# Gated delta-rule attention layer followed by a top-2 mixture of experts

A Trainium2 kernel in raw Bass, and a series of changes to it. Each change is traced through the code, then its result is given.

The kernel runs in phases: `build_gates` computes the decay and beta gates, `build_heads` computes the chunked attention, and `build_moe` computes the output projection, the layer norms and the experts. `build_heads` walks 4 head groups by 4 token blocks, each block holding 4 chunks of 128 tokens, with a `Fori` over the first three groups and an unrolled last group. All five engines run the same ordered list of steps, and while one block is processed the projections of the next one are made. Buffers such as `raw`, `acc`, `o`, `oT` and `fin` come in pairs. The order between instructions is written by hand with semaphores, whose thresholds mostly come from `count` and `cnt`.

## The inputs

The reference program's inputs, by name, type and shape:

~~~text
L0_attn_hidden_states: float32 [1, 2048, 512]
L0_attn_W_qkv: float32 [512, 6144]
L0_attn_conv_w: float32 [6144, 1, 4]
L0_attn_W_z: float32 [512, 2048]
L0_attn_W_b: float32 [512, 16]
L0_attn_W_a: float32 [512, 16]
L0_attn_dt_bias: float32 [16]
L0_attn_A_log: float32 [16]
L0_attn_norm_weight: float32 [128]
L0_attn_W_out: float32 [2048, 512]
L0_ffn_w_gate_router: float32 [8, 512]
L0_ffn_w_gate_proj: float32 [8, 192, 512]
L0_ffn_w_up_proj: float32 [8, 192, 512]
L0_ffn_w_down_proj: float32 [8, 512, 192]
~~~

## The kernel

This version passes the check below. Parts that the changes do not touch are left out, as marked.

~~~python
import numpy as np
import concourse.bass as bass
import concourse.mybir as mybir
from concourse.alu_op_type import AluOpType as ALU
F32 = mybir.dt.float32
ACT = mybir.ActivationFunctionType
AX = mybir.AxisListType
P = 128
T, D = 2048, 512
H, HG = 16, 4
NG = H // HG
BT = 512
NB = T // BT
NC = BT // P
KD = D // P
NQ = 5
Q_G, Q_BETA, Q_EG, Q_TAIL, Q_TOT = range(NQ)
TAPS = 4
NCONV = 3 * HG
NTILE = 4 * HG
LEVELS = (16, 32, 64)
SB = 16
E_, FF = 8, 192
FT = E_ * FF // P
EPS = 1e-6
LN_EPS = 1e-5
NTT = T // P
def count(g, tb, per, k=0):
    return g * (NB * per) + (tb * per + k)
def even(ap, lv):
    return ap.rearrange("p (n two l) -> p n two l", two=2, l=lv)[:, :, 0, :]
def odd(ap, lv):
    return ap.rearrange("p (n two l) -> p n two l", two=2, l=lv)[:, :, 1, :]
def over_cols(ap, n):
    return ap.unsqueeze(2).to_broadcast([P, ap.shape[1], n])
def over_heads(ap, m):
    return ap.unsqueeze(1).to_broadcast([P, m, ap.shape[1]])
def stage_steps(more):
# ... lines 39 to 85 left out
def build(nc, xT, x_tok, w_qkvz, w_ba, conv_w, dt_b, a_log, norm_w, w_out, w_r, w_gate, w_up,
          w_down, m_le, m_gt, m_ones, m_id, m_lv, m_pow, m_eye, m_tri, out):
    oT_d = nc.dram_tensor("oT_d", [NTT, P, H, P], F32).ap()
    ub_d = nc.dram_tensor("ub_d", [P, SB, SB], F32).ap()
    zb_d = nc.dram_tensor("zb_d", [2, P, SB, SB], F32).ap()
    names = [0]
    def sem(name):
        return nc.alloc_semaphore(name)
    from contextlib import ExitStack
    with ExitStack() as keep:
        gates = keep.enter_context(nc.sbuf_tensor("gates", [P, NG * NB, NQ, NC * HG], F32))
        mle = keep.enter_context(nc.sbuf_tensor("mle", [P, P], F32))
        mgt = keep.enter_context(nc.sbuf_tensor("mgt", [P, P], F32))
        ident = keep.enter_context(nc.sbuf_tensor("ident", [P, P], F32))
        bank = [keep.enter_context(nc.psum_tensor(f"bank{i}", [P, 512], F32)) for i in range(8)]
# ... lines 101 to 109 left out
def build_gates(nc, ctx, sem, bank, gates, mle, mgt, ident, xT, w_ba, dt_b, a_log, m_le, m_gt,
                m_ones, m_id):
    def sb(name, shape):
        return ctx.enter_context(nc.sbuf_tensor(name, shape, F32))
    N = NTT * H
# ... lines 115 to 133 left out
    def by_group(src, g):
        return src[:, :, g * HG:(g + 1) * HG].rearrange("p (t c) h -> p t c h", c=NC)
    with nc.Block() as block:
        @block.sync
        def _(sp_):
            for t, s in ((wba[:, :, :], w_ba), (dtb[:, :], dt_b), (alog[:, :], a_log),
                         (mle[:, :], m_le), (mgt[:, :], m_gt), (ones[:, :], m_ones),
                         (ident[:, :], m_id)):
                sp_.dma_start(t, s).then_inc(s_const, 16)
            for b in range(NB):
                sp_.dma_start(xs[:, b, :, :], xT[b]).then_inc(s_x[b], 16)
        @block.tensor
        def _(pe):
            ab = bank[0][:, :].rearrange("p (n c) -> p n c", c=2 * H)
            pe.wait_ge(s_const, 7 * 16)
            for n in range(NTT):
                b, c = divmod(n, NC)
                if c == 0:
                    pe.wait_ge(s_x[b], 16)
                for k in range(KD):
                    last = nc.tensor.matmul(ab[:, n, :], xs[:, b, k, c * P:(c + 1) * P],
                                            wba[:, k, :], start=k == 0, stop=k == KD - 1)
            last.then_inc(s_ab, 1)
            pe.wait_ge(s_v, 7)
            rhs = gg[:, :, :].rearrange("p n h -> p (n h)")
            nc.tensor.matmul(bank[1][:, 0:N], mle[:, :], rhs, start=True, stop=True)
            nc.tensor.matmul(bank[2][:, 0:N], mgt[:, :], rhs, start=True, stop=True)
            nc.tensor.matmul(bank[3][:, 0:N], ones[:, :], rhs, start=True, stop=True).then_inc(s_sum, 1)
        @block.scalar
        def _(act):
            ab = bank[0][:, :].rearrange("p (n c) -> p n c", c=2 * H)
            act.wait_ge(s_ab, 1)
            nc.scalar.activation(beta[:, :, :], ab[:, :, 0:H], ACT.Sigmoid).then_inc(s_beta, 1)
            nc.scalar.activation(ea[:, :], alog[:, :], ACT.Exp).then_inc(s_a, 1)
            act.wait_ge(s_v, 3)
            nc.scalar.activation(ex[:, :, :], absl[:, :, :], ACT.Exp, scale=-1.0).then_inc(s_a, 1)
            act.wait_ge(s_v, 4)
            nc.scalar.activation(lg[:, :, :], ex1[:, :, :], ACT.Ln).then_inc(s_a, 1)
            act.wait_ge(s_sum, 1)
            for q, b in ((Q_EG, 1), (Q_TAIL, 2), (Q_TOT, 3)):
                v = bank[b][:, 0:N].rearrange("p (n h) -> p n h", h=H)
                for g in range(NG):
                    nc.scalar.activation(gv[:, g, :, q, :, :], by_group(v, g), ACT.Exp).then_inc(s_end, 1)
            act.wait_ge(s_end, 3 * NG)
        @block.vector
        def _(dve):
            ab = bank[0][:, :].rearrange("p (n c) -> p n c", c=2 * H)
            dve.wait_ge(s_beta, 1)
            nc.vector.tensor_tensor(lin[:, :, :], ab[:, :, H:2 * H], over_heads(dtb[:, :], NTT),
                                    ALU.add).then_inc(s_v, 1)
            dve.wait_ge(s_v, 1)
            nc.vector.tensor_scalar(neg[:, :, :], lin[:, :, :], -1.0, None, ALU.mult).then_inc(s_v, 1)
            dve.wait_ge(s_v, 2)
            nc.vector.tensor_tensor(absl[:, :, :], lin[:, :, :], neg[:, :, :], ALU.max).then_inc(s_v, 1)
            dve.wait_ge(s_a, 2)
            nc.vector.tensor_scalar(ex1[:, :, :], ex[:, :, :], 1.0, None, ALU.add).then_inc(s_v, 1)
            nc.vector.tensor_scalar(relu[:, :, :], lin[:, :, :], 0.0, None, ALU.max).then_inc(s_v, 1)
            dve.wait_ge(s_a, 3)
            dve.wait_ge(s_v, 5)
            nc.vector.tensor_tensor(sp[:, :, :], relu[:, :, :], lg[:, :, :], ALU.add).then_inc(s_v, 1)
            dve.wait_ge(s_v, 6)
            nc.vector.scalar_tensor_tensor(gg[:, :, :], sp[:, :, :], -1.0, over_heads(ea[:, :], NTT),
                                           ALU.mult, ALU.mult).then_inc(s_v, 1)
            dve.wait_ge(s_v, 7)
            for g in range(NG):
                nc.vector.tensor_copy(gv[:, g, :, Q_G, :, :], by_group(gg, g))
                nc.vector.tensor_copy(gv[:, g, :, Q_BETA, :, :], by_group(beta, g)).then_inc(s_v, 1)
            dve.wait_ge(s_v, 7 + NG)
def build_heads(nc, ctx, sem, bank, gates, mle, mgt, ident, xT, w_qkvz, conv_w, norm_w, m_lv,
                m_pow, m_eye, oT_d, ub_d, zb_d):
    def sb(name, shape):
        return ctx.enter_context(nc.sbuf_tensor(name, shape, F32))
    W = sb("W", [P, 4, KD, 512])
# ... lines 207 to 216 left out
    UP = sb("UP", [P, NC, HG, 2, P])
    kd = sb("kd", [P, NC, HG, P])
    vh = sb("vh", [P, NC, HG, P])
    Z = sb("Z", [P, NC * HG, P])
    ZT = sb("ZT", [P, NC * HG, P])
    WL = [sb(f"WL{lv}", [P, HG, P]) for lv in LEVELS]
    E = sb("E", [P, NC, HG * P])
# ... lines 224 to 238 left out
    nw = sb("nw", [P, 1])
    d_const = sem("h_const")
    d_w = [sem(f"h_dw{j}") for j in range(4)]
    d_x = [sem(f"h_dx{j}") for j in range(2)]
    d_gat, d_ub, d_zd, d_zs = (sem("h_" + n) for n in ("gathered", "ub_in", "zb_out", "z_scat"))
    d_st = [sem(f"h_st{j}") for j in range(2)]
    pe_p, pe_seg, pe_kq, pe_v, pe_gram, pe_w, pe_z, pe_ks, pe_qs, pe_y, pe_ky, pe_py, pe_ot = (
        sem("pe_" + n) for n in ("p", "seg", "kq", "v", "gram", "w", "z", "ks", "qs", "y", "ky",
                                 "py", "ot"))
    a_p, a_silu, a_z, a_exp, a_sq, a_qs, a_y, a_sq2, a_ot = (
        sem("a_" + n) for n in ("p", "silu", "z", "exp", "sq", "qs", "y", "sq2", "ot"))
    v_init, v_gs, v_cw, v_hin, v_t1, v_t2, v_conv, v_red, v_n2, v_rk, v_a, v_kts, v_kd, v_vh, v_up = (
        sem("v_" + n) for n in ("init", "gs", "cw", "hin", "tap1", "tap2", "conv", "red", "n2",
                                "rk", "a", "kts", "kd", "vh", "up"))
    v_bm, v_base, v_zt, v_w, v_z, v_s0, v_s, v_r, v_o, v_ssq = (
        sem("v_" + n) for n in ("bm", "base", "zt", "w", "z", "s0", "s", "r", "o", "ssq"))
    p_zero, p_gm, p_pw, p_rq, p_rqs, p_am, p_e2, p_sd, p_u, p_f, p_un = (
        sem("p_" + n) for n in ("zero", "gm", "pw", "rq", "rqs", "am", "e2", "sd", "u", "f", "un"))
    def proj(pe, g, tb, p_par, t, k, first):
        if k == 0:
            if t % 4 == 0:
                pe.wait_ge(d_w[t // 4], g * 16 + 16)
            if t == 0:
                pe.wait_ge(d_x[tb % 2], g * 32 + (tb // 2) * 16 + 16)
            if not (first and t < 2):
                pe.wait_ge(a_p, count(g, tb, NTILE, t - 1))
        b = bank[t % 2]
        if t < NCONV:
# ... lines 267 to 272 left out
        if k == KD - 1:
            mm.then_inc(pe_p, 1)
    def act_proj(act, g, tb, par, t, first, st=None):
        act.wait_ge(pe_p, count(g, tb, NTILE, t + 1))
        b = bank[t % 2]
        if t < NCONV:
            if t == 0 and tb == 0:
                act.wait_ge(v_cw, g + 1)
            if not (first and t < 2):
                act.wait_ge(v_conv, count(g, tb, NCONV, t - 1))
                act.wait_ge(a_silu, count(g, tb, NCONV, t - 1))
            nc.scalar.copy(raw[t % 2][:, TAPS - 1:], b[:, :])
            nc.scalar.activation(acc[t % 2][:, :], b[:, :], ACT.Copy,
                                 scale=cw[:, t * TAPS + 3:t * TAPS + 4]).then_inc(a_p, 1)
        if 1 <= t <= NCONV:
            u = t - 1
            act.wait_ge(v_conv, count(g, tb, NCONV, u + 1))
            if st is not None and u == 0:
                act.wait_ge(pe_qs, count(*st, NC))
            if st is not None and u == 2 * HG:
                act.wait_ge(pe_v, count(*st, NC, NC))
            dst = qk[par][:, u, :] if u < 2 * HG else vT[:, u - 2 * HG, :]
            nc.scalar.activation(dst, acc[u % 2][:, :], ACT.Silu).then_inc(a_silu, 1)
        if t >= NCONV:
            c = t - NCONV
            if st is not None:
                act.wait_ge(p_u, count(*st, NC, c + 1))
            nc.scalar.activation(zs[:, c, :], b[:, :], ACT.Silu).then_inc(a_p, 1)
    def dve_proj(dve, g, tb, t):
        if t >= NCONV:
            return
        n = count(g, tb, NCONV, t)
        if t == 0 and tb == 0:
            nc.vector.tensor_copy(cw[:, :], cwall[:, bass.ds(g, 1), :].rearrange("p a c -> p (a c)")
                                  ).then_inc(v_cw, 1)
            dve.wait_ge(v_cw, g + 1)
        dve.wait_ge(a_p, count(g, tb, NTILE, t + 1))
        rw, ac = raw[t % 2], acc[t % 2]
        if tb == 0:
            nc.vector.memset(rw[:, 0:TAPS - 1], 0.0).then_inc(v_hin, 1)
        else:
            nc.vector.tensor_copy(rw[:, 0:TAPS - 1], hist[:, t, :]).then_inc(v_hin, 1)
        dve.wait_ge(v_hin, n + 1)
        nc.vector.tensor_copy(hist[:, t, :], rw[:, BT:BT + TAPS - 1])
        for tap, done in ((2, v_t1), (1, v_t2), (0, v_conv)):
            nc.vector.scalar_tensor_tensor(ac[:, :], rw[:, tap:tap + BT],
                                           cw[:, t * TAPS + tap:t * TAPS + tap + 1], ac[:, :],
                                           ALU.mult, ALU.add).then_inc(done, 1)
            if tap:
                dve.wait_ge(done, n + 1)
    def next_block(g, tb):
        return (g, tb + 1) if tb + 1 < NB else (g + 1, 0)
    def stages(eng, run):
        with eng.Fori(0, NG - 1) as g:
            for tb in range(NB):
                run(g, tb, True)
        for tb in range(NB):
            run(NG - 1, tb, tb + 1 < NB)
    with nc.Block() as block:
        @block.sync
        def _(sp):
            for t, s in ((cwall[:, :, :], conv_w), (lvm[:, :, :], m_lv), (powe[:, :], m_pow),
                         (Zb[:, :, :], m_eye), (nw[:, :], norm_w)):
                sp.dma_start(t, s).then_inc(d_const, 16)
            sp.dma_start(xb[0][:, :, :], xT[0]).then_inc(d_x[0], 16)
            for j in range(4):
                sp.dma_start(W[:, j, :, :], w_qkvz[0, j]).then_inc(d_w[j], 16)
            sp.dma_start(xb[1][:, :, :], xT[1]).then_inc(d_x[1], 16)
            def stage(g, tb, more):
                st = (g, tb)
                if more and not (isinstance(g, int) and tb + 2 >= NB):
                    sp.wait_ge(pe_p, count(*st, NTILE, NTILE))
                    sp.dma_start(xb[tb % 2][:, :, :], xT[(tb + 2) % NB]).then_inc(d_x[tb % 2], 16)
                for step, *a in stage_steps(more):
                    if step == "GATHER":
                        sp.wait_ge(v_up, count(*st, 2 * NC, 2 * NC))
                        for b in range(P // SB):
                            rows = slice(b * SB, (b + 1) * SB)
                            sp.dma_start(
                                ub_d[b * NC * HG:(b + 1) * NC * HG].rearrange("n j i -> j n i"),
                                UP[rows, :, :, 0, rows].rearrange("p c h i -> p (c h) i")
                            ).then_inc(d_gat, 16)
                        sp.wait_ge(d_gat, count(*st, 128, 128))
                        sp.dma_start(Ub[:, :, :], ub_d).then_inc(d_ub, 16)
                    if step == "BASE":
                        sp.wait_ge(v_base, count(*st, 1, 1))
                        sp.dma_start(zb_d[0], Zb[:, :, :]).then_inc(d_zd, 16)
                        sp.wait_ge(v_zt, count(*st, 1, 1))
                        sp.wait_ge(p_zero, count(*st, 1, 1))
                        sp.dma_start(zb_d[1], ZbT[:, :, :]).then_inc(d_zd, 16)
                        sp.wait_ge(d_zd, count(*st, 32, 32))
                        for i, z in ((0, Z), (1, ZT)):
                            for b in range(P // SB):
                                rows = slice(b * SB, (b + 1) * SB)
                                sp.dma_start(
                                    z[rows, :, rows],
                                    zb_d[i, b * NC * HG:(b + 1) * NC * HG].rearrange("n j i -> j n i")
                                ).then_inc(d_zs, 16)
                    if step == "P" and tb == NB - 2 and a[0] % 4 == 3 and not isinstance(g, int):
                        j = a[0] // 4
                        sp.wait_ge(pe_p, count(*next_block(g, tb), NTILE, 4 * j + 4))
                        sp.dma_start(W[:, j, :, :], w_qkvz[bass.ds(g + 1, 1), j].rearrange(
                            "a p k n -> (a p) k n")).then_inc(d_w[j], 16)
                    if step == "OT":
                        c = a[0]
                        sp.wait_ge(a_ot, count(*st, NC, c + 1))
                        hs = oT_d[tb * NC + c][:, bass.ds(g * HG, HG), :]
                        sp.dma_start(hs, oT[c % 2][:, :, :]).then_inc(d_st[c % 2], 16)
            stages(sp, stage)
            for j in range(2):
                sp.wait_ge(d_st[j], NG * NB * NC // 2 * 16)
        @block.tensor
        def _(pe):
            for t in range(NTILE):
                for k in range(KD):
                    proj(pe, 0, 0, 0, t, k, True)
            pe.wait_ge(v_init, 1)
            def stage(g, tb, more):
                st = (g, tb)
                q_, k_ = qk[tb % 2][:, 0:HG, :], qk[tb % 2][:, HG:2 * HG, :]
                for step, *a in stage_steps(more):
# ... lines 394 to 397 left out
                    elif step == "SEG":
                        pe.wait_ge(p_gm, count(*st, NC, c + 1))
                        if c < 2:
                            pe.wait_ge(v_w, count(*st, 3 * NC))
                            pe.wait_ge(v_z, count(*st, 3 * NC))
                        else:
                            pe.wait_ge(a_exp, count(*st, NC, c - 1))
                        nc.tensor.matmul(bank[6 + c % 2][:, :], mgt[:, :],
                                         gm[c % 2][:, :, :].rearrange("p h i -> p (h i)"),
                                         start=True, stop=True).then_inc(pe_seg, 1)
                    elif step == "K1":
                        if c == 0:
                            pe.wait_ge(a_silu, count(*st, NCONV, NCONV))
                            pe.wait_ge(a_y, count(*st, NC))
                            pe.wait_ge(a_qs, count(*st, NC))
                            pe.wait_ge(a_exp, count(*st, NC, NC))
                            pe.wait_ge(v_o, count(*st, NC))
                            pe.wait_ge(a_ot, count(*st, NC))
                        else:
                            pe.wait_ge(v_kd, count(*st, NC, c))
                            pe.wait_ge(a_sq, count(*st, 2 * NC, 2 * c))
                        for h in range(HG):
                            mm = nc.tensor.transpose(bank[2][:, h * P:(h + 1) * P], k_[:, h, tok], ident[:, :])
                        mm.then_inc(pe_kq, 1)
                        for h in range(HG):
                            mm = nc.tensor.transpose(bank[3][:, h * P:(h + 1) * P], q_[:, h, tok], ident[:, :])
# ... lines 424 to 510 left out
        def _(act):
            act.wait_ge(d_const, 5 * 16)
            for t in range(NTILE):
                act_proj(act, 0, 0, 0, t, True)
            def stage(g, tb, more):
                st = (g, tb)
                for step, *a in stage_steps(more):
                    c = a[0]
                    if step == "P":
                        act_proj(act, *next_block(g, tb), (tb + 1) % 2, c, False, st)
                    elif step == "SEG":
                        act.wait_ge(pe_seg, count(*st, NC, c + 1))
                        if c == 0:
                            act.wait_ge(v_up, count(*st, 2 * NC))
                        nc.scalar.activation(E[:, c, :], bank[6 + c % 2][:, :], ACT.Exp).then_inc(a_exp, 1)
                    elif step == "K1":
                        act.wait_ge(v_red, count(*st, NC, c))
                        if c == 0:
                            act.wait_ge(v_ssq, count(*st, NC))
                        for i in range(2):
                            act.wait_ge(pe_kq, count(*st, 2 * NC, 2 * c + 1 + i))
                            nc.scalar.activation(
                                sqt[:, i * HG:(i + 1) * HG, :].rearrange("p h i -> p (h i)"),
                                bank[2 + i][:, :], ACT.Square).then_inc(a_sq, 1)
                    elif step == "KS":
                        act.wait_ge(pe_qs, count(*st, NC, c + 1))
                        act.wait_ge(v_o, count(*st, NC, c))
                        for h in range(HG):
                            ins = nc.scalar.activation(
                                qse[:, h, :], bank[3][:, h * P:(h + 1) * P], ACT.Copy,
                                scale=gs[tb % 2][:, Q_EG, c * HG + h:c * HG + h + 1])
                        ins.then_inc(a_qs, 1)
                    elif step == "Y":
                        act.wait_ge(pe_y, count(*st, NC, c + 1))
                        act.wait_ge(pe_py, count(*st, NC, c))
                        nc.scalar.copy(y[:, :, :].rearrange("p h i -> p (h i)"), bank[2][:, :]).then_inc(a_y, 1)
                    elif step == "G":
                        act.wait_ge(p_u, count(*st, NC, c + 1))
                        act.wait_ge(v_ssq, count(*st, NC, c))
                        nc.scalar.activation(sq2, o[c % 2][:, :, :], ACT.Square,
                                             scale=float(P) ** -0.5).then_inc(a_sq2, 1)
                    elif step == "OT":
                        act.wait_ge(pe_ot, count(*st, NC, c + 1))
                        act.wait_ge(d_st[c % 2], count(*st, 32, 16 * (c // 2)))
                        nc.scalar.activation(oT[c % 2][:, :, :].rearrange("p h i -> p (h i)"),
                                             bank[5][:, :], ACT.Copy, scale=nw[:, 0:1]).then_inc(a_ot, 1)
            stages(act, stage)
        @block.vector
        def _(dve):
# ... lines 560 to 565 left out
            def stage(g, tb, more):
# ... lines 567 to 573 left out
                for step, *a in stage_steps(more):
# ... lines 575 to 619 left out
                    elif step == "W":
                        lv = a[1]
                        n = 3 * c + lv
                        L = LEVELS[lv]
# ... lines 624 to 629 left out
                    elif step == "Z":
                        lv = a[1]
                        n = 3 * c + lv
                        L = LEVELS[lv]
# ... lines 634 to 662 left out
            def stage_and_reset(g, tb, more):
                if tb == 0:
                    if True:
                        dve.wait_ge(pe_qs, count(g, 0, NC))
                        dve.wait_ge(p_sd, count(g, 0, NC))
                    nc.vector.memset(S[:, :, :], 0.0).then_inc(v_s0, 1)
                stage(g, tb, more)
            stages(dve, stage_and_reset)
        @block.gpsimd
        def _(pool):
            pool.wait_ge(d_const, 5 * 16)
            def stage(g, tb, more):
                st = (g, tb)
                gsc = gs[tb % 2]
                pool.wait_ge(v_gs, count(*st, 1, 1))
                for step, *a in stage_steps(more):
                    c = a[0]
                    hs = slice(c * HG, (c + 1) * HG)
                    if step == "SEG":
                        if c < 2:
                            pool.wait_ge(pe_seg, count(*st, NC))
                        else:
                            pool.wait_ge(pe_seg, count(*st, NC, c - 1))
                        nc.gpsimd.tensor_tensor(gm[c % 2][:, :, :], over_heads(mle[:, :], HG),
                                                over_cols(gsc[:, Q_G, hs], P), ALU.mult).then_inc(p_gm, 1)
                    elif step == "K1":
                        pool.wait_ge(v_n2, count(*st, NC, c + 1))
                        nc.gpsimd.tensor_tensor(pw[:, c, :], n2e[:, c, :], powe[:, 0:2 * HG], ALU.pow).then_inc(p_pw, 1)
                        pool.wait_ge(v_a, count(*st, NC, c + 1))
                        pool.wait_ge(pe_seg, count(*st, NC, NC))
                        pool.wait_ge(v_up, count(*st, 2 * NC, 2 * c))
                        nc.gpsimd.tensor_tensor(aM[:, :, :], over_heads(mle[:, :], HG),
                                                over_cols(av[:, c, :], P), ALU.mult).then_inc(p_am, 1)
                        pool.wait_ge(p_am, count(*st, NC, c + 1))
                        pool.wait_ge(a_exp, count(*st, NC, c + 1))
                        e = E[:, c, :].rearrange("p (h i) -> p h i", h=HG)
                        nc.gpsimd.tensor_tensor(e, e, aM[:, :, :], ALU.mult).then_inc(p_e2, 1)
                        pool.wait_ge(p_pw, count(*st, NC, c + 1))
                        nc.gpsimd.tensor_tensor(rq[:, c, 0:HG], pw[:, c, HG:2 * HG], powe[:, 2 * HG:3 * HG],
                                                ALU.mult).then_inc(p_rq, 1)
                        pool.wait_ge(p_rq, count(*st, NC, c + 1))
                        nc.gpsimd.tensor_tensor(rq[:, c, HG:2 * HG], rq[:, c, 0:HG], rq[:, c, 0:HG],
                                                ALU.mult).then_inc(p_rqs, 1)
                    elif step == "BASE":
                        nc.gpsimd.memset(Z[:, :, :], 0.0)
                        nc.gpsimd.memset(ZT[:, :, :], 0.0).then_inc(p_zero, 1)
                    elif step == "KS":
                        if c == 0 and tb == 0:
                            pool.wait_ge(v_s0, g + 1)
                        else:
                            pool.wait_ge(v_s, count(*st, NC, c))
                        nc.gpsimd.tensor_tensor(Sd[:, :, :], S[:, :, :], over_cols(gsc[:, Q_TOT, hs], P),
                                                ALU.mult).then_inc(p_sd, 1)
                    elif step == "KY":
                        pool.wait_ge(v_o, count(*st, NC, c + 1))
                        if c == 0:
                            pool.wait_ge(a_p, count(*st, NTILE, NTILE))
                        of = o[c % 2][:, :, :].rearrange("p h i -> p (h i)")
                        nc.gpsimd.tensor_tensor(of, of, zs[:, c, :], ALU.mult).then_inc(p_u, 1)
                    elif step == "G":
                        n = count(*st, 4 * NC, 4 * c)
                        pool.wait_ge(v_ssq, count(*st, NC, c + 1))
                        pool.wait_ge(p_rqs, count(*st, NC, c + 1))
                        nc.gpsimd.tensor_tensor(fm[:, :], ssq[:, :], rq[:, c, HG:2 * HG], ALU.mult).then_inc(p_f, 1)
                        pool.wait_ge(p_f, n + 1)
                        nc.gpsimd.tensor_tensor(fe[:, :], fm[:, :], powe[:, 3 * HG:4 * HG], ALU.add).then_inc(p_f, 1)
                        pool.wait_ge(p_f, n + 2)
                        nc.gpsimd.tensor_tensor(fp[:, :], fe[:, :], powe[:, HG:2 * HG], ALU.pow).then_inc(p_f, 1)
                        pool.wait_ge(p_f, n + 3)
                        nc.gpsimd.tensor_tensor(fac[:, :], fp[:, :], rq[:, c, 0:HG], ALU.mult).then_inc(p_f, 1)
                        pool.wait_ge(p_f, n + 4)
                        nc.gpsimd.tensor_tensor(o[c % 2][:, :, :], o[c % 2][:, :, :],
                                                over_cols(fac[:, :], P), ALU.mult).then_inc(p_un, 1)
            stages(pool, stage)
def build_moe(nc, ctx, sem, bank, ident, x_tok, w_out, w_r, w_gate, w_up, w_down, m_tri, oT_d, out):
    def sb(name, shape):
        return ctx.enter_context(nc.sbuf_tensor(name, shape, F32))
    NP = E_ // 2
# ... lines 741 to 767 left out
    m_o = [sem(f"m_o{i}") for i in range(2)]
    m_x = [sem(f"m_x{i}") for i in range(2)]
    m_out = [sem(f"m_out{i}") for i in range(2)]
    e_op, e_xt, e_rt, e_g, e_u, e_ht, e_dn = (sem("e_" + n) for n in ("op", "xt", "rt", "g", "u", "ht", "dn"))
    c_xt, c_sg, c_ht, c_ex = (sem("c_" + n) for n in ("xt", "sg", "ht", "ex"))
    w_init, w_s, w_st, w_mv, w_ve, w_x1, w_sc, w_top, w_nm, w_cmp, w_sel, w_wt, w_h, w_s2, w_fin = (
        sem("w_" + n) for n in ("init", "s", "st", "mv", "ve", "x1", "sc", "top", "nm", "cmp",
                                "sel", "wt", "h", "s2", "fin"))
    q_r = sem("q_rstd")
    bO, bX, bR, bG, bU, bD = bank[0], bank[1], bank[2], bank[3:5], bank[5:7], bank[7]
    def cnt(i, u, per, k=0):
        return i * (2 * per) + (u * per + k)
    def follow(i, u):
        return (i, 1) if u == 0 else (i + 1, 0)
    def tiles(eng, run):
        n = NTT // 2
        with eng.Fori(0, n - 1) as i:
            run(i, 0, True)
            run(i, 1, True)
        run(n - 1, 0, True)
        run(n - 1, 1, False)
    with nc.Block() as block:
        @block.sync
        def _(sp):
            sp.dma_start(wr[:, :, :], w_r).then_inc(m_c, 16)
            sp.dma_start(tri[:, :, :], m_tri).then_inc(m_c, 16)
            sp.dma_start(oin[0][:, :, :], oT_d[0]).then_inc(m_o[0], 16)
            sp.dma_start(wo[:, :, :], w_out).then_inc(m_wo, 16)
            sp.dma_start(xin[0][:, :], x_tok[0]).then_inc(m_x[0], 16)
            sp.dma_start(oin[1][:, :, :], oT_d[1]).then_inc(m_o[1], 16)
            sp.dma_start(xin[1][:, :], x_tok[1]).then_inc(m_x[1], 16)
            sp.dma_start(wg[:, :, :], w_gate).then_inc(m_wg, 16)
            sp.dma_start(wu[:, :, :], w_up).then_inc(m_wu, 16)
            sp.dma_start(wd[:, :, :], w_down).then_inc(m_wd, 16)
            def run(i, u, more):
                last = isinstance(i, int)
                if not last:
                    sp.wait_ge(e_op, cnt(i, u, 1, 1))
                    sp.dma_start(oin[u][:, :, :], oT_d[bass.ds(i * 2 + (u + 2), 1)].rearrange(
                        "a p h t -> (a p) h t")).then_inc(m_o[u], 16)
                    sp.wait_ge(w_s, cnt(i, u, 1, 1))
                    sp.dma_start(xin[u][:, :], x_tok[bass.ds(i * 2 + (u + 2), 1)].rearrange(
                        "a p d -> (a p) d")).then_inc(m_x[u], 16)
                sp.wait_ge(w_fin, cnt(i, u, 1, 1))
                dst = out[2 * i + u] if last else out[bass.ds(i * 2 + u, 1)].rearrange("a p d -> (a p) d")
                sp.dma_start(dst, fin[u][:, :]).then_inc(m_out[u], 16)
            tiles(sp, run)
            for u in range(2):
                sp.wait_ge(m_out[u], NTT // 2 * 16)
        @block.tensor
        def _(pe):
            def op(i, u, first=False):
                pe.wait_ge(m_o[u], i * 16 + 16)
                if not first:
                    pe.wait_ge(w_s, cnt(i, u, 1))
                for h in range(H):
                    mm = nc.tensor.matmul(bO[:, :], oin[u][:, h, :], wo[:, h, :], start=h == 0, stop=h == H - 1)
                mm.then_inc(e_op, 1)
            def xt(i, u):
                pe.wait_ge(w_x1, cnt(i, u, 1, 1))
                for k in range(KD):
                    mm = nc.tensor.transpose(bX[:, k * P:(k + 1) * P], x1n[u][:, k * P:(k + 1) * P], ident[:, :])
                mm.then_inc(e_xt, 1)
                pe.wait_ge(c_xt, cnt(i, u, 1, 1))
                for k in range(KD):
                    mm = nc.tensor.matmul(bR[:, 0:E_], x1T[u][:, k, :], wr[:, k, :], start=k == 0, stop=k == KD - 1)
                mm.then_inc(e_rt, 1)
            pe.wait_ge(m_c, 32)
            pe.wait_ge(m_wo, 16)
            op(0, 0, True)
            xt(0, 0)
            pe.wait_ge(m_wg, 16)
            pe.wait_ge(m_wu, 16)
            pe.wait_ge(m_wd, 16)
            def run(i, u, more):
                for q in range(NP):
                    cols = slice(q * 2 * FF, (q + 1) * 2 * FF)
                    pe.wait_ge(w_h, cnt(i, u, NP, max(q - 1, 0)))
                    for k in range(KD):
                        mm = nc.tensor.matmul(bG[q % 2][:, 0:2 * FF], x1T[u][:, k, :], wg[:, k, cols],
                                              start=k == 0, stop=k == KD - 1)
                    mm.then_inc(e_g, 1)
                    for k in range(KD):
                        mm = nc.tensor.matmul(bU[q % 2][:, 0:2 * FF], x1T[u][:, k, :], wu[:, k, cols],
                                              start=k == 0, stop=k == KD - 1)
                    mm.then_inc(e_u, 1)
                if more:
                    op(*follow(i, u))
                pe.wait_ge(w_h, cnt(i, u, NP, NP))
                for j in range(FT // 4):
                    pe.wait_ge(c_ht, cnt(i, u, FT // 4, j))
                    for m in range(4):
                        f = 4 * j + m
                        mm = nc.tensor.transpose(bX[:, m * P:(m + 1) * P], hid[:, f * P:(f + 1) * P], ident[:, :])
                    mm.then_inc(e_ht, 1)
                pe.wait_ge(w_s2, cnt(i, u, 1))
                for j in range(FT // 4):
                    pe.wait_ge(c_ht, cnt(i, u, FT // 4, j + 1))
                    for m in range(4):
                        f = 4 * j + m
                        mm = nc.tensor.matmul(bD[:, :], hT[:, f, :], wd[:, f, :], start=f == 0, stop=f == FT - 1)
                mm.then_inc(e_dn, 1)
                if more:
                    xt(*follow(i, u))
            tiles(pe, run)
        @block.scalar
        def _(act):
            def xt(i, u):
                act.wait_ge(e_xt, cnt(i, u, 1, 1))
                nc.scalar.copy(x1T[u][:, :, :].rearrange("p k t -> p (k t)"), bX[:, :]).then_inc(c_xt, 1)
                act.wait_ge(w_nm, cnt(i, u, 1, 1))
                nc.scalar.activation(ex[:, :], sc[:, :], ACT.Exp, bias=nm[:, 0:1]).then_inc(c_ex, 1)
            xt(0, 0)
            def run(i, u, more):
                for q in range(NP):
                    act.wait_ge(e_g, cnt(i, u, NP, q + 1))
                    act.wait_ge(w_h, cnt(i, u, NP, max(q - 1, 0)))
                    nc.scalar.activation(sg[q % 2][:, :], bG[q % 2][:, 0:2 * FF], ACT.Silu).then_inc(c_sg, 1)
                for j in range(FT // 4):
                    act.wait_ge(e_ht, cnt(i, u, FT // 4, j + 1))
                    act.wait_ge(e_dn, cnt(i, u, 1))
                    nc.scalar.copy(hT[:, 4 * j:4 * j + 4, :].rearrange("p f t -> p (f t)"),
                                   bX[:, :]).then_inc(c_ht, 1)
                if more:
                    xt(*follow(i, u))
            tiles(act, run)
        @block.gpsimd
        def _(pool):
            nc.gpsimd.memset(mhalf[:, :], -0.5).then_inc(w_init, 1)
            pool.wait_ge(w_init, 1)
            def rs(n):
                pool.wait_ge(w_ve, n)
                nc.gpsimd.tensor_tensor(rstd[:, :], ve[:, :], mhalf[:, :], ALU.pow).then_inc(q_r, 1)
            rs(1)
            def run(i, u, more):
                n = cnt(i, u, 2, 1)
                if more:
                    rs(n + 1)
                    rs(n + 2)
                else:
                    rs(n + 1)
            tiles(pool, run)
        @block.vector
        def _(dve):
            def norm(src, dst, n, done):
                nc.vector.bn_stats(st6[:, :], src).then_inc(w_st, 1)
                dve.wait_ge(w_st, n)
                nc.vector.memset(pad[:, :], 0.0)
                nc.vector.bn_aggr(mv[:, :], st6[:, :]).then_inc(w_mv, 1)
                dve.wait_ge(w_mv, n)
                nc.vector.tensor_scalar(ve[:, :], mv[:, 1:2], LN_EPS, None, ALU.add).then_inc(w_ve, 1)
                dve.wait_ge(q_r, n)
                nc.vector.tensor_scalar(dst, src, mv[:, 0:1], rstd[:, 0:1], ALU.subtract, ALU.mult).then_inc(done, 1)
            def ln1(i, u, n):
                dve.wait_ge(e_op, cnt(i, u, 1, 1))
                dve.wait_ge(m_x[u], i * 16 + 16)
                nc.vector.tensor_tensor(s1[:, :], bO[:, :], xin[u][:, :], ALU.add).then_inc(w_s, 1)
                dve.wait_ge(w_s, cnt(i, u, 1, 1))
                norm(s1[:, :], x1n[u][:, :], n, w_x1)
            def router(i, u):
                dve.wait_ge(e_rt, cnt(i, u, 1, 1))
                nc.vector.tensor_copy(sc[:, :], bR[:, 0:E_]).then_inc(w_sc, 1)
                dve.wait_ge(w_sc, cnt(i, u, 1, 1))
                nc.vector.tensor_reduce(top[:, :], sc[:, :], AX.X, ALU.max).then_inc(w_top, 1)
                mine = sc[:, :].unsqueeze(2).to_broadcast([P, E_, E_])
                other = sc[:, :].unsqueeze(1).to_broadcast([P, E_, E_])
                m = cnt(i, u, 5)
                nc.vector.tensor_tensor(gt[:, :, :], other, mine, ALU.is_gt)
                nc.vector.tensor_tensor(ge[:, :, :], other, mine, ALU.is_ge).then_inc(w_cmp, 1)
                dve.wait_ge(w_top, cnt(i, u, 1, 1))
                nc.vector.tensor_scalar(nm[:, :], top[:, 0:1], -1.0, None, ALU.mult).then_inc(w_nm, 1)
                dve.wait_ge(w_cmp, m + 1)
                nc.vector.tensor_tensor(gtt[:, :, :], ge[:, :, :], tri[:, :, :], ALU.mult).then_inc(w_cmp, 1)
                dve.wait_ge(w_cmp, m + 2)
                nc.vector.tensor_tensor(ge[:, :, :], gtt[:, :, :], gt[:, :, :], ALU.max).then_inc(w_cmp, 1)
                dve.wait_ge(w_cmp, m + 3)
                nc.vector.tensor_reduce(rank[:, :], ge[:, :, :], AX.X, ALU.add).then_inc(w_cmp, 1)
                dve.wait_ge(w_cmp, m + 4)
                nc.vector.tensor_scalar(sel[:, :], rank[:, :], 2.0, None, ALU.is_lt).then_inc(w_cmp, 1)
                dve.wait_ge(w_cmp, m + 5)
                n = cnt(i, u, 3)
                dve.wait_ge(c_ex, cnt(i, u, 1, 1))
                nc.vector.tensor_tensor(es[:, :], ex[:, :], sel[:, :], ALU.mult).then_inc(w_sel, 1)
                dve.wait_ge(w_sel, n + 1)
                nc.vector.tensor_reduce(den[:, :], es[:, :], AX.X, ALU.add).then_inc(w_sel, 1)
                dve.wait_ge(w_sel, n + 2)
                nc.vector.reciprocal(rden[:, :], den[:, :]).then_inc(w_sel, 1)
                dve.wait_ge(w_sel, n + 3)
                nc.vector.tensor_scalar(wt[u][:, :], es[:, :], rden[:, 0:1], None, ALU.mult).then_inc(w_wt, 1)
            dve.wait_ge(m_c, 32)
            ln1(0, 0, 1)
            router(0, 0)
            def run(i, u, more):
                n = cnt(i, u, 2, 1)
                dve.wait_ge(w_wt, cnt(i, u, 1, 1))
                for q in range(NP):
                    dve.wait_ge(c_sg, cnt(i, u, NP, q + 1))
                    dve.wait_ge(e_u, cnt(i, u, NP, q + 1))
                    if q == 0:
                        dve.wait_ge(e_ht, cnt(i, u, FT // 4))
                    for m in range(2):
                        e = 2 * q + m
                        ins = nc.vector.scalar_tensor_tensor(
                            hid[:, e * FF:(e + 1) * FF], sg[q % 2][:, m * FF:(m + 1) * FF], wt[u][:, e:e + 1],
                            bU[q % 2][:, m * FF:(m + 1) * FF], ALU.mult, ALU.mult)
                    ins.then_inc(w_h, 1)
                if more:
                    ln1(*follow(i, u), n + 1)
                dve.wait_ge(e_dn, cnt(i, u, 1, 1))
                nc.vector.tensor_tensor(s2[:, :], bD[:, :], x1n[u][:, :], ALU.add).then_inc(w_s2, 1)
                dve.wait_ge(w_s2, cnt(i, u, 1, 1))
                dve.wait_ge(m_out[u], i * 16)
                norm(s2[:, :], fin[u][:, :], n + 2 if more else n + 1, w_fin)
                if more:
                    router(*follow(i, u))
            tiles(dve, run)
def kernel(L0_attn_hidden_states, L0_attn_W_qkv, L0_attn_conv_w, L0_attn_W_z, L0_attn_W_b, L0_attn_W_a,
           L0_attn_dt_bias, L0_attn_A_log, L0_attn_norm_weight, L0_attn_W_out, L0_ffn_w_gate_router,
           L0_ffn_w_gate_proj, L0_ffn_w_up_proj, L0_ffn_w_down_proj):
    import concourse.bacc as bacc
    from concourse.bass_utils import run_bass_kernel_spmd
    def a(v):
        return np.asarray(v)
# ... lines 991 to 1000 left out
    arrays = {
# ... lines 1002 to 1019 left out
        "m_pow": np.tile(np.array([0.5] * HG + [-0.5] * HG + [float(P) ** -0.5] * HG + [EPS] * HG, np.float32), (P, 1)),
        "m_eye": np.tile(np.eye(SB, dtype=np.float32), (P, 1, 1)),
        "m_tri": np.tile((e2 < e1).astype(np.float32), (P, 1, 1)),
# ... lines 1023 to 1025 left out
    for name, v in arrays.items():
        arrays[name] = np.ascontiguousarray(v)
        args[name] = nc.dram_tensor("in_" + name, arrays[name].shape, F32, kind="ExternalInput").ap()
    out = nc.dram_tensor("out", [NTT, P, D], F32, kind="ExternalOutput").ap()
# ... lines 1030 to 1033 left out
~~~

## The check

Each version is built for the chip and then run in the instruction-level simulator with its race detector on. The run must end, and the outputs must be finite and agree with the reference within bounds. A version can fail by a data race (a PSUM bank conflict among them), a semaphore race, a deadlock, NaN or inf, wrong values, a read of memory that it has not written, or a refusal by the build. The simulator fills memory that was never written with NaN and refuses most reads of bytes that still belong to an earlier tile.

## Change 1, to the kernel above

~~~diff
--- before.py
+++ after.py
@@ -698,12 +698,13 @@
                         e = E[:, c, :].rearrange("p (h i) -> p h i", h=HG)
                         nc.gpsimd.tensor_tensor(e, e, aM[:, :, :], ALU.mult).then_inc(p_e2, 1)
                         pool.wait_ge(p_pw, count(*st, NC, c + 1))
-                        nc.gpsimd.tensor_tensor(rq[:, c, 0:HG], pw[:, c, HG:2 * HG], powe[:, 2 * HG:3 * HG],
+                        nc.gpsimd.tensor_scalar(rq[:, c, 0:HG], pw[:, c, HG:2 * HG], float(P) ** -0.5, None,
                                                 ALU.mult).then_inc(p_rq, 1)
                         pool.wait_ge(p_rq, count(*st, NC, c + 1))
                         nc.gpsimd.tensor_tensor(rq[:, c, HG:2 * HG], rq[:, c, 0:HG], rq[:, c, 0:HG],
                                                 ALU.mult).then_inc(p_rqs, 1)
                     elif step == "BASE":
+                        pool.wait_ge(pe_y, count(*st, NC))
                         nc.gpsimd.memset(Z[:, :, :], 0.0)
                         nc.gpsimd.memset(ZT[:, :, :], 0.0).then_inc(p_zero, 1)
                     elif step == "KS":
~~~

The change computes `rq[:, c, 0:HG]` with an immediate factor instead of a slice of `powe`, and adds a wait on `pe_y` before the memsets of `Z` and `ZT`. Two things are to be checked: whether the immediate equals the value held in `powe[:, 2 * HG:3 * HG]`, and whether `pe_y` can reach the awaited count before the current block's `BASE` step.

`m_pow` is built as `[0.5] * HG + [-0.5] * HG + [float(P) ** -0.5] * HG + [EPS] * HG` in `np.float32`, and SyncE loads it into `powe`. The slice `powe[:, 2 * HG:3 * HG]` is columns 8 to 11, each holding 128 ** -0.5. The immediate is the same expression and the operands are `F32`, so the product is the same. The instruction still follows the `p_pw` wait and still adds one to `p_rq`, so the next `p_rq` wait keeps its meaning.

`count(*st, NC)` is 16g + 4tb. ScalarE's `Y` step waits for `pe_y` at `count(*st, NC, c + 1)`, so a block has four increments, and the new threshold counts earlier blocks only. It is 0 in the first block.

`stages` runs the blocks in one order on every engine, so at `BASE` GpSimd has already issued all its earlier-block work. A block's `Y` needs nothing from a later block's GpSimd steps: the last block runs the same `stage` with none behind it. In the printed lines, the extra `P` steps of the others wait on GpSimd's semaphores only at `p_u`, for their own block. The wait is met and closes no circle.

Verdict: it passes the check.

Result: the version passed the check.

## Change 2, to the kernel above

~~~diff
--- before.py
+++ after.py
@@ -280,7 +280,6 @@
                 act.wait_ge(v_cw, g + 1)
             if not (first and t < 2):
                 act.wait_ge(v_conv, count(g, tb, NCONV, t - 1))
-                act.wait_ge(a_silu, count(g, tb, NCONV, t - 1))
             nc.scalar.copy(raw[t % 2][:, TAPS - 1:], b[:, :])
             nc.scalar.activation(acc[t % 2][:, :], b[:, :], ACT.Copy,
                                  scale=cw[:, t * TAPS + 3:t * TAPS + 4]).then_inc(a_p, 1)
~~~

The change removes the ScalarE wait on `a_silu` that stood before `raw[t % 2]` and `acc[t % 2]` are refilled in `act_proj`. Two things are to be checked: whether the Silu read of `acc[t % 2]` for tile `t - 2` is ordered before the new write, and whether the remaining `v_conv` wait covers VectorE's last accesses to `raw[t % 2]` and `acc[t % 2]`.

In the opening loop `act_proj(act, 0, 0, 0, t, True)`, call 0 writes `raw[0]` and `acc[0]` and raises `a_p` to 1. Call 1 fills the other pair, waits for `v_conv` at 1 and issues the Silu that reads `acc[0]`. Call 2 waits for `pe_p` at 3 and `v_conv` at 1, then copies into `raw[0]` and writes `acc[0]`.

Both waits reach ScalarE's own past only through `a_p`. VectorE's taps for tile 0 waited for `a_p` at 1, and TensorE's tile 2 also waited for `a_p` at 1. That value stands for call 0's write, before the Silu was issued, so no semaphore puts the Silu's read before the new write of `acc[0]`. The Trainium skill (ScalarE: Activation LUTs) gives back-to-back ACTIVATEs an overlap of about 93 ns, which the 512-column copy between the two outlasts, but the race detector asks for a semaphore all the same.

On VectorE, the write of the first three columns of `raw[0]`, the `hist` copy and three taps are the accesses to `raw[0]` and `acc[0]`, and the last tap, issued after all the others, carries `v_conv`. That side is covered. The first reuse of `acc[0]` is a data race within ScalarE.

Verdict: it fails with a data race.

Result: the version failed with a data race.

~~~text
RaceCondition: Single-core race (core 0)
WRITE(acc0) without proper synchronization with prior op READ(acc0) which is Activation instruction #21, but this WRITE is only synchronized with Activation instructions through #18.
Prior Instruction I-5044 : ACT Activation wait:S[v_conv]>=1 out=[dt.float32@qk0_set:[[4096, 128], [1, 512]]] in=[dt.float32@acc0_set:[[512, 128], [1, 512]], 0, 1, 0] func=ActivationFunctionType.Silu  update:S[a_silu]++1
Current Instruction I-5048 : ACT Activation out=[dt.float32@acc0_set:[[512, 128], [1, 512]]] in=[dt.float32@bank0_set:[[512, 128], [1, 512]], 0, dt.float32@cw_set+11:[[48, 128], [1, 1]], 0] func=ActivationFunctionType.Copy  update:S[a_p]++1
~~~

## Change 3, to the kernel above

~~~diff
--- before.py
+++ after.py
@@ -704,6 +704,7 @@
                         nc.gpsimd.tensor_tensor(rq[:, c, HG:2 * HG], rq[:, c, 0:HG], rq[:, c, 0:HG],
                                                 ALU.mult).then_inc(p_rqs, 1)
                     elif step == "BASE":
+                        pool.wait_ge(pe_y, count(*st, NC))
                         nc.gpsimd.memset(Z[:, :, :], 0.0)
                         nc.gpsimd.memset(ZT[:, :, :], 0.0).then_inc(p_zero, 1)
                     elif step == "KS":
@@ -725,7 +726,7 @@
                         pool.wait_ge(p_rqs, count(*st, NC, c + 1))
                         nc.gpsimd.tensor_tensor(fm[:, :], ssq[:, :], rq[:, c, HG:2 * HG], ALU.mult).then_inc(p_f, 1)
                         pool.wait_ge(p_f, n + 1)
-                        nc.gpsimd.tensor_tensor(fe[:, :], fm[:, :], powe[:, 3 * HG:4 * HG], ALU.add).then_inc(p_f, 1)
+                        nc.gpsimd.tensor_scalar(fe[:, :], fm[:, :], 1.0 / P, EPS, ALU.mult, ALU.add).then_inc(p_f, 1)
                         pool.wait_ge(p_f, n + 2)
                         nc.gpsimd.tensor_tensor(fp[:, :], fe[:, :], powe[:, HG:2 * HG], ALU.pow).then_inc(p_f, 1)
                         pool.wait_ge(p_f, n + 3)
~~~

The change adds a `pe_y` wait before the memsets of `Z` and `ZT`, and computes `fe` from `fm` with immediates `1.0 / P` and `EPS` instead of adding a `powe` slice. Two things are to be checked: whether `pe_y` can reach the awaited count before the block's `BASE` step, and whether `fe` is the intended mean square plus `EPS`, counting every scale from `sq2` onward.

`count(*st, NC)` is 16g + 4tb, and ScalarE's `Y` waits on `pe_y` show four increments per block. The threshold counts earlier blocks only. At `BASE` GpSimd has issued all its work for those blocks, and the last block runs the same `stage` with no later GpSimd step to draw on, while the printed `P` steps of the other blocks wait on GpSimd only at `p_u` of their own block, so a `Y` does not depend on a later block's `BASE`. The wait is met.

ScalarE's `G` step writes `sq2` as `ACT.Square` of `o[c % 2]` with `scale=float(P) ** -0.5`. The scale is applied before the square, so each element is already o² / 128. `fm` is `ssq` times the squared factor in `rq`, and the kernel adds `EPS` to it directly. The new line first multiplies `fm` by `1.0 / P`, dividing by 128 a second time.

`fp` raises `fe` to -0.5, so where `EPS` is negligible `fac` grows by the square root of 128, about 11.3. `o` carries that factor through `oT_d` into `bO`, where `s1` adds the unscaled `xin`. The layer norm cannot cancel a factor on one term alone, so the output values are wrong.

Verdict: it gives wrong values.

Result: the version gave wrong values.

~~~text
output 0 (1, 2048, 512): relative error 6.483e-01 (under 2e-2 is asked for); farthest at (0, 660, 393): -1.8911921977996826 for 1.5842105150222778
~~~
